# Ending the attention-phase step loops at the same step on every engine, and moving one late weight-split call into the vector step

A Trainium2 kernel in raw Bass, reviewed for correctness before it was run.

## The reference

~~~python
import numpy as np
import jax
import jax.numpy as jnp
def _softmax(x, axis=-1):
    return jax.nn.softmax(x, axis=axis)
def _gelu(x):
    return jax.nn.gelu(x, approximate=True)
def _silu(x):
    return jax.nn.silu(x)
def _sigmoid(x):
    return jax.nn.sigmoid(x)
def _layernorm(x, axis=-1, eps=1e-05):
    m = jnp.mean(x, axis=axis, keepdims=True)
    v = jnp.var(x, axis=axis, keepdims=True)
    return (x - m) / jnp.sqrt(v + eps)
def _scatter_add(tgt, idx, src, axis=0):
    return tgt.at[idx].add(src)
def _segment_sum(src, seg, n):
    return jax.ops.segment_sum(src, seg, n)
kernel_name = 'mk_xattn_ffn_d1_seqx_r4_268c5f'
def setup_inputs(seed: int=0):
    np.random.seed(seed)
    _w = jnp.asarray
    def _rec_inputs():
        import jax
        import jax.numpy as jnp
        _rk = jax.random.key(seed)
        x = -0.0002928 + 1 * jax.random.normal(jax.random.fold_in(_rk, 1), (2, 1024, 256), jnp.float32)
        _lenS = 1024 - jax.random.randint(jax.random.fold_in(_rk, 7), (2,), 0, max(1, 1024 // 4) + 1, jnp.int32)
        _lenS2 = 77 - jax.random.randint(jax.random.fold_in(_rk, 8), (2,), 0, max(1, 77 // 4) + 1, jnp.int32)
        _ctx_1024P = jax.random.normal(jax.random.fold_in(_rk, 11), (2, 16, 256), jnp.float32)
        _ctx_1024c = jax.random.dirichlet(jax.random.fold_in(_rk, 511), 0.3 * jnp.ones((16,), jnp.float32), (2, 77))
        _ctx_1024t = jnp.einsum('bsk,bkd->bsd', _ctx_1024c, _ctx_1024P)
        _ctx_1024t = _ctx_1024t * jax.lax.rsqrt(jnp.mean(jnp.square(_ctx_1024t)) + 1e-12) * 0.953939
        ctx_1024 = -1.39393e-06 + 0.999914 * (_ctx_1024t + 0.3 * jax.random.normal(jax.random.fold_in(_rk, 611), (2, 77, 256), jnp.float32))
        _validS = jnp.arange(1024)[None, :] < _lenS[:, None]
        _validS2 = jnp.arange(77)[None, :] < _lenS2[:, None]
        _causal = jnp.tril(jnp.ones((1024, 1024), dtype=bool))
        mask_BxSxS2_bk1 = jnp.broadcast_to(_validS2[:, None, :], (2, 1024, 77))
        return (x, ctx_1024, mask_BxSxS2_bk1)
    x, ctx_1024, mask_BxSxS2_bk1 = _rec_inputs()
    def _L0_xattn_setup():
        import jax, jax.numpy as jnp
        import numpy as np
        DIM = 256
        HEADS = 16
        DIM_HEAD = 64
        INNER = HEADS * DIM_HEAD
        B, N = (2, 512)
        key = jax.random.key(seed)
        ks = jax.random.split(key, 8)
        q = jax.random.normal(ks[0], (B, N, DIM), dtype=jnp.float32)
        k = jax.random.normal(ks[1], (B, N, DIM), dtype=jnp.float32)
        v = jax.random.normal(ks[2], (B, N, DIM), dtype=jnp.float32)
        causal = jnp.triu(jnp.ones((N, N), dtype=jnp.bool_), k=1)
        mask = jnp.broadcast_to(causal, (B, N, N))
        s = 0.02
        Wq = jax.random.normal(ks[3], (DIM, INNER), dtype=jnp.float32) * s
        Wk = jax.random.normal(ks[4], (DIM, INNER), dtype=jnp.float32) * s
        Wv = jax.random.normal(ks[5], (DIM, INNER), dtype=jnp.float32) * s
        Wo = jax.random.normal(ks[6], (INNER, DIM), dtype=jnp.float32) * s
        bo = jnp.zeros((DIM,), dtype=jnp.float32)
        return {'q': q, 'k': k, 'v': v, 'mask': mask, 'Wq': Wq, 'Wk': Wk, 'Wv': Wv, 'Wo': Wo, 'bo': bo}
    _L0_xattn_all = _L0_xattn_setup()
    _L0_xattn_in = {k: v for k, v in _L0_xattn_all.items() if k in ('Wq', 'Wk', 'Wv', 'Wo', 'bo')}
    del _L0_xattn_all
    def _L0_ffn_setup():
        import jax, jax.numpy as jnp
        import numpy as np
        TOP_K = 2
        ROUTE_SCALE = 1.0
        EPS = 1e-20
        key = jax.random.key(seed)
        ks = jax.random.split(key, 8)
        dim, hid, E, X = (256, 704, 8, 1)
        std = 0.02
        x = jax.random.normal(ks[0], (2, 512, dim), dtype=jnp.float32)
        w1 = jax.random.normal(ks[1], (E, hid, dim), dtype=jnp.float32) * std
        w2 = jax.random.normal(ks[2], (E, dim, hid), dtype=jnp.float32) * std
        w3 = jax.random.normal(ks[3], (E, hid, dim), dtype=jnp.float32) * std
        new_w1 = jax.random.normal(ks[4], (X, hid, dim), dtype=jnp.float32) * std
        new_w2 = jnp.zeros((X, dim, hid), dtype=jnp.float32)
        new_w3 = jax.random.normal(ks[5], (X, hid, dim), dtype=jnp.float32) * std
        gate_weight = jax.random.normal(ks[6], (E, dim), dtype=jnp.float32) * std
        new_gate_weight = jax.random.normal(ks[7], (X, dim), dtype=jnp.float32) * std
        gate_bias = jnp.zeros((X,), dtype=jnp.float32)
        return dict(x=x, w1=w1, w2=w2, w3=w3, new_w1=new_w1, new_w2=new_w2, new_w3=new_w3, gate_weight=gate_weight, new_gate_weight=new_gate_weight, gate_bias=gate_bias)
    _L0_ffn_all = _L0_ffn_setup()
    _L0_ffn_in = {k: v for k, v in _L0_ffn_all.items() if k in ('w1', 'w2', 'w3', 'new_w1', 'new_w2', 'new_w3', 'gate_weight', 'new_gate_weight', 'gate_bias')}
    del _L0_ffn_all
    return {'x': x, 'ctx_1024': ctx_1024, 'mask_BxSxS2_bk1': mask_BxSxS2_bk1, 'L0_xattn_Wq': _L0_xattn_in['Wq'], 'L0_xattn_Wk': _L0_xattn_in['Wk'], 'L0_xattn_Wv': _L0_xattn_in['Wv'], 'L0_xattn_Wo': _L0_xattn_in['Wo'], 'L0_xattn_bo': _L0_xattn_in['bo'], 'L0_ffn_w1': _L0_ffn_in['w1'], 'L0_ffn_w2': _L0_ffn_in['w2'], 'L0_ffn_w3': _L0_ffn_in['w3'], 'L0_ffn_new_w1': _L0_ffn_in['new_w1'], 'L0_ffn_new_w2': _L0_ffn_in['new_w2'], 'L0_ffn_new_w3': _L0_ffn_in['new_w3'], 'L0_ffn_gate_weight': _L0_ffn_in['gate_weight'], 'L0_ffn_new_gate_weight': _L0_ffn_in['new_gate_weight'], 'L0_ffn_gate_bias': _L0_ffn_in['gate_bias']}
def reference(x, ctx_1024, mask_BxSxS2_bk1, L0_xattn_Wq, L0_xattn_Wk, L0_xattn_Wv, L0_xattn_Wo, L0_xattn_bo, L0_ffn_w1, L0_ffn_w2, L0_ffn_w3, L0_ffn_new_w1, L0_ffn_new_w2, L0_ffn_new_w3, L0_ffn_gate_weight, L0_ffn_new_gate_weight, L0_ffn_gate_bias):
    import jax
    import jax.numpy as jnp
    def _L0_xattn_ref(q, k, v, mask, Wq, Wk, Wv, Wo, bo):
        import jax, jax.numpy as jnp
        import numpy as np
        DIM = 256
        HEADS = 16
        DIM_HEAD = 64
        INNER = HEADS * DIM_HEAD
        B, N = (2, 512)
        h, d = (HEADS, DIM_HEAD)
        scale = d ** (-0.5)
        b, n, _ = q.shape
        def heads_split(x):
            return x.reshape(b, -1, h, d).transpose(0, 2, 1, 3)
        qh = heads_split(q @ Wq)
        kh = heads_split(k @ Wk)
        vh = heads_split(v @ Wv)
        dots = jnp.einsum('bhid,bhjd->bhij', qh, kh) * scale
        mask_value = -jnp.finfo(dots.dtype).max
        dots = jnp.where(mask[:, None, :, :], mask_value, dots)
        attn = jax.nn.softmax(dots, axis=-1)
        out = jnp.einsum('bhij,bhjd->bhid', attn, vh)
        out = out.transpose(0, 2, 1, 3).reshape(b, n, h * d)
        out = out @ Wo + bo
        return out
    def _L0_ffn_ref(x, w1, w2, w3, new_w1, new_w2, new_w3, gate_weight, new_gate_weight, gate_bias):
        import jax, jax.numpy as jnp
        import numpy as np
        TOP_K = 2
        ROUTE_SCALE = 1.0
        EPS = 1e-20
        bs, slen, dim = x.shape
        x_flat = x.reshape(-1, dim)
        ew1 = jnp.concatenate([w1, new_w1], axis=0)
        ew2 = jnp.concatenate([w2, new_w2], axis=0)
        ew3 = jnp.concatenate([w3, new_w3], axis=0)
        gate = jnp.concatenate([gate_weight, new_gate_weight], axis=0)
        e_orig = w1.shape[0]
        e_tot = gate.shape[0]
        bias = jnp.concatenate([jnp.zeros((e_orig,), x.dtype), gate_bias])
        scores = jax.nn.sigmoid((x_flat @ gate.T + bias).astype(jnp.float32))
        top_scores, selected = jax.lax.top_k(scores, TOP_K)
        top_scores = top_scores / (jnp.sum(top_scores, axis=-1, keepdims=True) + EPS)
        top_scores = top_scores * ROUTE_SCALE
        onehot = jax.nn.one_hot(selected, e_tot, dtype=jnp.float32)
        cw = jnp.einsum('tk,tke->te', top_scores, onehot)
        out = jnp.zeros_like(x_flat)
        for e in range(e_tot):
            h = jax.nn.silu(x_flat @ ew1[e].T) * (x_flat @ ew3[e].T)
            out = out + cw[:, e:e + 1] * (h @ ew2[e].T)
        return out.reshape(bs, slen, dim)
    x = x + _L0_xattn_ref(_layernorm(x, axis=-1), ctx_1024, ctx_1024, mask_BxSxS2_bk1, L0_xattn_Wq, L0_xattn_Wk, L0_xattn_Wv, L0_xattn_Wo, L0_xattn_bo)
    x = x + _L0_ffn_ref(_layernorm(x, axis=-1), L0_ffn_w1, L0_ffn_w2, L0_ffn_w3, L0_ffn_new_w1, L0_ffn_new_w2, L0_ffn_new_w3, L0_ffn_gate_weight, L0_ffn_new_gate_weight, L0_ffn_gate_bias)
    return x
_drawn_inputs = setup_inputs
def setup_inputs(seed=0):
    import zlib
    import numpy as np
    out = dict(_drawn_inputs(seed))
    spreads = {'L0_xattn_bo': (0.0, 0.1), 'L0_ffn_new_w2': (0.0, 0.273)}
    factors = {'L0_xattn_Wq': 6.908,
     'L0_xattn_Wk': 6.908,
     'L0_ffn_w1': 2.95,
     'L0_ffn_w2': 2.789,
     'L0_ffn_w3': 2.767}
    for name, (base, spread) in spreads.items():
        noise = np.random.default_rng([zlib.crc32(name.encode()), seed]).standard_normal(out[name].shape)
        drawn = base * np.exp(spread * noise) if base else spread * noise
        out[name] = jnp.asarray(drawn.astype(out[name].dtype))
    for name, factor in factors.items():
        out[name] = (out[name] * factor).astype(out[name].dtype)
    return out
~~~

## The kernel before

This version failed with a data race:

~~~text
RaceCondition: Single-core race (core 0)
WRITE(xn2_rows) without proper synchronization with prior op WRITE(xn2_rows) that updates xn2_late1 to 48, but this WRITE only waited on xn2_late1 >= 32. Both are SDMA packets (numbered per (queue, engine) ring, over the whole run, in the order their producers registered them): prior is packets on HWDGE queue of SP (qSPDynamicHW) engines 0,1,2,3,4,5,6,7,8,9,10,11,12,13,14,15 (#108 on engine 0); current is packets on HWDGE queue of SP (qSPDynamicHW) engines 0,1,2,3,4,5,6,7,8,9,10,11,12,13,14,15 (#109 on engine 0): same ring (engine 0), but no packet from #108 up to (not including) #109 carries  [cut]
Prior Instruction I-248 :  SP DMACopy wait:S[xn2_ok]>=16 out=[dt.float32@xn2_rows_set+491520:[[256, 128], [1, 256]]] in=[dt.float32@work_set+6400:[[9332, 128], [1, 256]]] queue=qSPDynamicHW mode=Copy oob_is_err=True cce_op=AluOpType.bypass single_packet=False ant_dge_precooked=True  update:S[xn2_late1]+=16
Current Instruction I-250 :  SP DMACopy wait:S[xn2_ok]>=16 out=[dt.float32@xn2_rows_set+491520:[[256, 128], [1, 256]]] in=[dt.float32@work_set+6400:[[9332, 128], [1, 256]]] queue=qSPDynamicHW mode=Copy oob_is_err=True cce_op=AluOpType.bypass single_packet=False ant_dge_precooked=True  update:S[xn2_late1]+=16
~~~

Parts that the change does not touch are left out, as marked.

~~~python
from contextlib import ExitStack
import numpy as np
import concourse.bass as bass
from concourse import mybir
F32, F16, BF16 = mybir.dt.float32, mybir.dt.float16, mybir.dt.bfloat16
I32, U32, U8 = mybir.dt.int32, mybir.dt.uint32, mybir.dt.uint8
ALU = mybir.AluOpType
ACT = mybir.ActivationFunctionType
AX = mybir.AxisListType
P = 128
B, N, D = 2, 1024, 256
T = B * N
J = 77
HEADS, DH = 16, 64
INNER = HEADS * DH
HJ = HEADS * J
HJP = 1280
NCH = HJP // P
PAIRS = HEADS // 2
PJ = 2 * J
KD = D // P
E9 = 9
HID = 704
HC = 6
HB = 2 * HID // P
HCUT = HID // P * P
NT = T // P
TPB = NT // B
NF = (2 * T - E9) // P + E9
TR = T + P
W13C = KD * 2 * HID
WC = W13C + HC * D
EARLY = 7
SLOTS = 3
# ... lines 35 to 37 left out
FAR = 65536.0
QC = WC // 4
SC_H = [6, 6, 4]
LN_EPS = 1e-5
SP_P, SP_B, SP_W = 1024.0, 64.0, 64.0
MASKED = -3.0e38
Z_ONE = 16.635532
C_ID, C_TRI, C_IOTA, C_REV, C_LT, C_TOK, C_P = 0, 128, 256, 384, 393, 474, 490
C_ALL = 491
# ... lines 47 to 49 left out
def build(nc, x, ctxT, mask, wq, wk, wv, wo, bo, wt, gate, gbias, consts, out):
    with ExitStack() as ctx:
        def sb(name, shape, dt):
            return ctx.enter_context(nc.sbuf_tensor(name, shape, dt))
        def sem(name):
            return ctx.enter_context(nc.semaphore(name))
# ... lines 56 to 58 left out
        xn2_rows = nc.dram_tensor("xn2_rows", [TR, D], F32, kind="Internal").ap()
# ... lines 60 to 77 left out
        WORK = 37328
        work = sb("work", [P, WORK], mybir.dt.uint8)
        ps = ctx.enter_context(nc.psum_tensor("ps", [P, 8, 512], F32))
# ... lines 81 to 87 left out
        LATE = EARLY * 2 * WC
# ... lines 89 to 104 left out
        b_hi, o = lview(o, [B, NCH, D], F16)
        assert o <= (E9 - EARLY) * 2 * WC * 2, o
        o = 2 * WC * 2
        vhot1, o = lview(o, [2 * K1, P], F16)
# ... lines 109 to 122 left out
        ROUTE = o
# ... lines 124 to 126 left out
        ROUTE_END = o
# ... lines 128 to 178 left out
        R = {}
# ... lines 180 to 230 left out
        A_FIRST, A_LAST, W_STEP = -2, NT + LAG_G, 2
# ... lines 232 to 235 left out
        F_FIRST, F_LAST = -3, NF + 5
        Y_BANKS = (7, 4)
        def onf(s, lag):
            return 0 <= s - lag < NF
        def on_w(n):
            return W_STEP <= n < W_STEP + 2 * EARLY
        def w_chunk(c, plane):
            off = (c // 4) * 2 * WC + plane * WC + (c % 4) * QC
# ... lines 244 to 255 left out
        K_BANKS, A_BANKS, V_BANKS, B_BANKS = (0, 1, 6, 7), (2, 3, 4, 5, 0, 1), (3, 4, 5, 6), (3, 4, 5, 6)
        RANK_BANK, ID_BANK, CW_BANK = (0, 5), (1, 6), (3, 6)
        A_TURN = 6
        B_CUTS = (0, 4, NCH)
        X_FIRST = 4
        def out_bank(i):
            return 6 if i < NT - 1 else 2
        def rank_of(ph):
            n = (K1 if ph == 0 else NT) + 1
            return ps[:, RANK_BANK[ph], 0:n * E9].rearrange("p (i e) -> p i e", e=E9)
        def map_of(ph):
            if ph == 0:
                return [ps[:, ID_BANK[0], 0:NF1]] + [ps[:, CW_BANK[0], v * NF1:(v + 1) * NF1] for v in range(2)]
            return [ps[:, ID_BANK[1], v * NF2:(v + 1) * NF2] for v in range(3)]
        block = ctx.enter_context(nc.Block())
        @block.sync
        def _(sp):
            half = INNER // 2
            sp.dma_start(ctx_sb, ctxT.rearrange("(k p) j -> p k j", p=P)).then_inc(ctx_in, 16)
            for g in range(2):
                sp.dma_start(wk_sb[:, :, g * half:(g + 1) * half],
                             wk[:, g * half:(g + 1) * half].rearrange("(k p) n -> p k n", p=P)).then_inc(wk_in[g], 16)
            sp.dma_start(mask32, mask).then_inc(mask_in, 16)
            for g in range(2):
                sp.dma_start(wq_sb[:, 4 * g:4 * g + 4],
                             wq[g * half:(g + 1) * half].rearrange("(m p) n -> p m n", p=P)).then_inc(wq_in[g], 16)
            x_tiles = x.rearrange("(i p) d -> p i d", p=P)
            sp.dma_start(x_all[:, 0:X_FIRST], x_tiles[:, 0:X_FIRST]).then_inc(xall_in[0], 16)
            sp.dma_start(con[:], consts).then_inc(con_in, 16)
            sp.wait_ge(zero_ok, 1)
            sp.dma_start(acc[T:TR, :], xnb[:, 0]).then_inc(zero_out, 16)
            sp.dma_start(xn2_rows[T:TR, :], xnb[:, 0]).then_inc(zero_out, 16)
            sp.dma_start(wv_sb, wv.rearrange("(k p) n -> p k n", p=P)).then_inc(wv_in, 16)
            for g in range(2):
                sp.dma_start(wo_sb[:, 4 * g:4 * g + 4],
                             wo[g * half:(g + 1) * half].rearrange("(m p) n -> p m n", p=P)).then_inc(wo_in[g], 16)
            sp.dma_start(x_all[:, X_FIRST:], x_tiles[:, X_FIRST:]).then_inc(xall_in[1], 16)
            sp.dma_start(bo_b[:], bo.partition_broadcast(P)).then_inc(bc_in, 16)
            sp.dma_start(gb_b[:], gbias.partition_broadcast(P)).then_inc(bc_in, 16)
            sp.dma_start(gate_sb[:], gate.rearrange("(k p) e -> p k e", p=P)).then_inc(bc_in, 16)
            def load_w(c):
                at_least(sp, w_lo_ok, c - SLOTS + 1)
                sp.dma_start(stage[:, c % SLOTS, :], wt[c // 4, :, c % 4 * QC:(c % 4 + 1) * QC]).then_inc(w_in[c % SLOTS], 16)
            def load_x(i):
                at_least(sp, xn_ok, i - 1)
                sp.dma_start(xbuf[:, i % 2], xv[i]).then_inc(x_in[i % 2], 16)
            def load_xr(i):
                at_least(sp, x1_ok, i - 1)
                sp.dma_start(xrb[:, i % 2], xv[i]).then_inc(xr_in[i % 2], 16)
            def store_x1(i):
                sp.wait_ge(x1_ok, i + 1)
                sp.dma_start(acc[i * P:(i + 1) * P, :], x1b[:, i % 2]).then_inc(x1_out[i % 2], 16)
            def store_xn2(i):
                sp.wait_ge(xn2_ok, i + 1)
                landed = xn2_out[i % 2] if i < K1 else xn2_late[i % 2]
                sp.dma_start(xn2_rows[i * P:(i + 1) * P, :], xn2b[:, i % 2]).then_inc(landed, 16)
            def step(n):
                if on(n, -2) and n >= 0:
                    load_x(n + 2)
                if on(n, LAG_X1 + 1):
                    store_x1(n - LAG_X1 - 1)
                if on(n, LAG_G):
                    store_xn2(n - LAG_G)
                if on(n, 1):
                    load_xr(n - 1)
                if on_w(n) or n == W_STEP + 2 * EARLY:
                    load_w(2 * (n - W_STEP) + 1)
                if on_w(n + 1) or on_w(n):
                    load_w(2 * (n + 1 - W_STEP))
            for n in range(A_LAST):
                step(n)
            store_xn2(NT - 1)
            load_w(4 * EARLY + 3)
            def turn_hidden(t):
                at_least(sp, w2_mm, t - 1)
                sp.wait_ge(hl_ok, t + 1)
                sp.dma_start_transpose(out=ht[:, t % 2], in_=hs[:, t % 2]).then_inc(ht_in[t % 2], 16)
            def turn_tokens(t):
                at_least(sp, w13_mm, 4 * (t - 1))
                sp.wait_ge(fxl_ok, t + 1)
                sp.dma_start_transpose(out=xt[:, t % 2], in_=xs[:, t % 2]).then_inc(xt_in[t % 2], 16)
            def fstep(n):
                if n == -2:
                    sp.wait_ge(out_mm, NT)
                if n == 1:
                    sp.wait_ge(x1_ok, NT)
                    for k in range(2):
                        sp.wait_ge(x1_out[k], 16 * NT // 2)
                if onf(n, 1):
                    turn_hidden(n - 1)
                if onf(n, -2):
                    turn_tokens(n + 2)
                if n == -1:
                    load_w(4 * E9 - 4)
                    load_w(4 * E9 - 3)
                if n == 0:
                    load_w(4 * E9 - 2)
                if n == 2:
                    load_w(4 * E9 - 1)
            for n in range(F_FIRST, F_LAST):
                fstep(n)
            for k in range(2):
                sp.wait_ge(s_out[k], 16 * (NF // 2))
        @block.tensor
        def _(pe):
            def head_values(w, m, bank):
                for k in range(KD):
                    mm = pe.matmul(ps[:, bank, 0:B * J], w[:, k, m * P:(m + 1) * P], ctx_sb[:, k, :],
                                   start=(k == 0), stop=(k == KD - 1))
                mm.then_inc(kv_mm, 1)
            def key_side(m0, m1):
                for m in range(m0, m1):
                    pe.wait_ge(k_ok, PAIRS if m >= 2 else m + 1)
                    pe.wait_ge(wq_in[m // 4], 16)
                    at_least(pe, a_lo_ok, 2 * m - 4)
                    for k in range(KD):
                        for r in range(2):
                            rows = slice(r * DH, (r + 1) * DH)
                            mm = pe.matmul(ps[:, A_BANKS[2 * (m % 3) + r], k * B * J:(k + 1) * B * J],
                                           wq_sb[rows, m, k * P:(k + 1) * P], kt[rows, m, :], start=(k == 0),
                                           stop=(k == KD - 1), skip_group_check=True)
                            if k == KD - 1:
                                mm.then_inc(a_mm, 1)
            def value_side():
                pe.wait_ge(wv_in, 16)
                for m in range(PAIRS):
                    for r in range(2):
                        at_least(pe, v_half[r], m - 3)
                    head_values(wv_sb, m, V_BANKS[m % 4])
            def make_b(c0, c1):
                for c in range(c0, c1):
                    at_least(pe, b_lo_ok, c - 3)
                    pairs = chunk_pairs(c)
                    pe.wait_ge(wo_in[pairs[-1] // 4], 16)
                    for r in range(2):
                        pe.wait_ge(v_half[r], PAIRS)
                    for b in range(B):
                        for m in pairs:
                            mm = pe.matmul(b_bank(c)[:, b], vz[:, m % 2, b, c * P:(c + 1) * P], wo_sb[:, m, :],
                                           start=(b == 0 and m == pairs[0]), stop=(b == B - 1 and m == pairs[-1]),
                                           skip_group_check=True)
# ... lines 397 to 468 left out
                pe.matmul(rank, trib[:], s16.rearrange("p i e -> p (i e)"), start=True, stop=False, skip_group_check=True)
                for i in range(n):
                    mm = pe.matmul(rank[:, (i + 1) * E9:].rearrange("p (i e) -> p i e", e=E9), onesb[:],
                                   s16[:, i, :].unsqueeze(1).to_broadcast([P, n - i, E9]), start=False, stop=(i == n - 1),
                                   skip_group_check=True)
                mm.then_inc(rank_mm, 1)
            def first_ids():
                for q in range(2 * K1):
                    pe.wait_ge(v1_ok, q // K1 + 1)
                    mm = pe.matmul(map_of(0)[0], vhot1[:, q, :], R["u1"][:, q // K1, q % K1, 0, :],
                                   start=(q == 0), stop=(q == 2 * K1 - 1))
                mm.then_inc(map_mm, 1)
            def first_weights():
                pe.wait_ge(u1_ok, 1)
                for q in range(2 * K1):
                    mm = pe.matmul(ps[:, CW_BANK[0], 0:2 * NF1], vhot1[:, q, :],
                                   R["u1"][:, q // K1, q % K1, 1:3, :].rearrange("p v t -> p (v t)"),
                                   start=(q == 0), stop=(q == 2 * K1 - 1))
                mm.then_inc(map_mm, 1)
            def second_map():
                for q in range(2 * NT):
                    pe.wait_ge(v2_ok, q // 8 + 1)
                    hot = vhot2a[:, q, :] if q < V2 else vhot2b[:, q - V2, :]
                    mm = pe.matmul(ps[:, ID_BANK[1], 0:3 * NF2], hot, u2[:, q // NT, q % NT].rearrange("p v t -> p (v t)"),
                                   start=(q == 0), stop=(q == 2 * NT - 1))
                mm.then_inc(map_mm, 1)
            def step(n):
                if n == LAG_OUT:
                    pe.wait_ge(b_lo_ok, NCH)
                if n == NT - 1:
                    gate_turn(n - LAG_G)
                if on(n, LAG_OUT):
                    prob_turn(n - LAG_OUT)
                if n in (0, 1):
                    scores(n)
                    if n == 0:
                        value_side()
                    norm_turn(n + 1)
                    make_b(*B_CUTS[n:n + 2])
                elif on(n, -1):
                    norm_turn(n + 1)
                if on(n, 0) and n not in (0, 1):
                    scores(n)
                if n == LAG_G:
                    pe.wait_ge(bc_in, 48)
                if n == NT - 1:
                    gate_logits(n - LAG_G)
                elif on(n, LAG_G):
                    if n != NT + 1:
                        gate_turn(n - LAG_G)
                if n == NT:
                    ranks(0)
                if on(n, LAG_OUT):
                    project(n - LAG_OUT)
                if n == NT + 1:
                    gate_turn(n - LAG_G)
                if on(n, LAG_G) and n != NT - 1:
                    gate_logits(n - LAG_G)
                if n == NT + 1:
                    first_ids()
            pe.wait_ge(con_in, 16)
            for n in range(A_FIRST, 0):
                step(n)
            key_side(A_TURN, PAIRS)
            pe.wait_ge(a_lo_ok, HEADS)
            pe.wait_ge(setup, 1)
            pe.wait_ge(mask_ok, 1)
            for n in range(A_LAST):
                step(n)
            step(A_LAST)
            first_weights()
            def weights(off, n):
                return w_all[:, bass.ds(off, n)]
            def up(t, wbase, after_gates):
                pe.wait_ge(xt_in[t % 2], (t // 2) * 16 + 16)
                half = HID // 2
                for c in range(4):
                    if c < 2:
                        at_least(pe, silu_ok, 2 * t + (c - 1))
                    else:
                        at_least(pe, h_ok, 2 * t + (c - 3))
                    for k in range(KD):
                        for n, (block, pl) in enumerate(((k, 0), (KD + k, 0), (k, 1))):
                            off = pl * WC + k * 2 * HID + c * half
                            mm = pe.matmul(ps[:, c, 0:half], xt[:, t % 2, block, :], weights(wbase + off, half),
                                           start=(k == 0 and n == 0), stop=(k == KD - 1 and n == 2))
                    mm.then_inc(w13_mm, 1)
                    if c == 1:
                        after_gates()
            def down(t, wbase):
                at_least(pe, y_ok, t - 1)
                pe.wait_ge(ht_in[t % 2], (t // 2) * 16 + 16)
                for c in range(HC):
                    terms = ((c, 0), (HC + c, 0), (c, 1)) if c < HC - 1 else ((c, 0), (c, 1))
                    for n, (block, pl) in enumerate(terms):
                        mm = pe.matmul(ps[:, Y_BANKS[t % 2], 0:D], ht[:, t % 2, block, :],
                                       weights(wbase + (pl * WC + W13C + c * D), D),
                                       start=(c == 0 and n == 0), stop=(c == HC - 1 and n == 1))
                mm.then_inc(w2_mm, 1)
            def expert(t):
                pe.wait_ge(eid_ok, 1 if t < NF1 else 2)
                return pe.value_load(eid[0:1, t:t + 1], min_val=0, max_val=E9 - 1)
            pe.wait_ge(x1_ok, NT)
            pe.wait_ge(lg_ok, NT)
            pe.wait_ge(tab_ok, 1)
            eids = {0: expert(0)}
            def next_expert(t):
                if t < NF:
                    eids[t] = expert(t)
            for s in range(NF + 2):
                if s < NF:
                    if s < 8:
                        pe.wait_ge(w_lo_ok, eids[s] * 4 + 4)
                    elif s == 8:
                        pe.wait_ge(w_lo_ok, 4 * E9)
                    up(s, eids[s] * (2 * WC), lambda: next_expert(s + 1))
                if s == 2:
                    ranks(1)
                if s == 10:
                    second_map()
                if s >= 2:
                    down(s - 2, eids.pop(s - 2) * (2 * WC))
        @block.scalar
        def _(act):
            def a_high(h):
                act.wait_ge(a_mm, h + 1)
                act.activation(a_hi[:, :, :, h * J:(h + 1) * J],
                               ps[:, A_BANKS[h % 6], 0:KD * B * J].rearrange("p (k b j) -> p k b j", k=KD, b=B),
                               ACT.Copy).then_inc(a_hi_ok, 1)
            def v_even(m):
                rows, j0 = slice(0, DH), m * PJ
                act.wait_ge(kv_mm, PAIRS + m + 1)
                act.activation(vz[rows, m % 2, :, j0:j0 + J],
                               ps[rows, V_BANKS[m % 4], 0:B * J].rearrange("p (b j) -> p b j", b=B),
                               ACT.Copy).then_inc(v_half[0], 1)
            for m in range(PAIRS):
                act.wait_ge(kv_mm, m + 1)
                act.activation(kt[:, m, :], ps[:, K_BANKS[m % 4], 0:B * J], ACT.Copy).then_inc(k_ok, 1)
            for h in range(2 * A_TURN):
                a_high(h)
            def b_high(c0, c1):
                for c in range(c0, c1):
                    act.wait_ge(b_mm, c + 1)
                    act.activation(b_hi[:, :, c, :], b_bank(c), ACT.Copy, scale=SP_B).then_inc(b_hi_ok, 1)
            def w_high(c):
                act.wait_ge(w_in[c % SLOTS], c // SLOTS * 16 + 16)
                act.activation(stage[:, c % SLOTS, :], stage[:, c % SLOTS, :], ACT.Copy, scale=SP_W).then_inc(w_sc_ok, 1)
                act.wait_ge(w_sc_ok, c + 1)
                act.activation(w_chunk(c, 0), stage[:, c % SLOTS, :], ACT.Copy).then_inc(w_hi_ok, 1)
            def w_direct(c):
                act.wait_ge(w_in[c % SLOTS], c // SLOTS * 16 + 16)
                act.activation(w_chunk(c, 0), stage[:, c % SLOTS, :], ACT.Copy, scale=SP_W).then_inc(w_hi_ok, 1)
            def x_high(i):
                act.wait_ge(xt_mm, i + 1)
                at_least(act, sc_mm, 3 * (i - 1))
                act.activation(x_h[:, i % 2], ps[:, 7, 0:D].rearrange("p (k t) -> p k t", k=KD), ACT.Copy).then_inc(xh_ok, 1)
            def exp(i):
                act.wait_ge(sub_ok, 3 * i + 3)
                act.activation(ebuf[i % 2][:, 0:HJ], ebuf[i % 2][:, 0:HJ], ACT.Exp, scale=DH ** -0.5).then_inc(exp_ok, 1)
            def p_high(i):
                at_least(act, out_mm, i)
                for g, (c0, c1) in enumerate(((0, 4), (4, 8), (8, 10))):
                    act.wait_ge(pt_mm, 3 * i + g + 1)
                    act.activation(pt_h[:, c0:c1, :], ps[:, 3 + g, 0:(c1 - c0) * P].rearrange("p (c t) -> p c t", t=P),
                                   ACT.Copy, scale=SP_P).then_inc(ph_ok, 1)
            def gate_copy(i):
                act.wait_ge(xn2t_mm, i + 1)
                at_least(act, gate_mm, i)
                act.activation(xn2t, ps[:, 7, 0:D].rearrange("p (k t) -> p k t", k=KD), ACT.Copy).then_inc(xn2t_ok, 1)
            def sigmoids(ph):
                lo, hi = (0, K1) if ph == 0 else (K1, NT)
                act.wait_ge(top_ok, ph + 1)
                act.activation(R["sgm"][:, :, lo:hi], R["m"][:, :, lo:hi], ACT.Sigmoid).then_inc(sig_ok, 1)
            def step(n):
                if on(n, LAG_OUT):
                    p_high(n - LAG_OUT)
                if n == 0:
                    act.wait_ge(vz_ok, 1)
                    for m in range(4):
                        v_even(m)
                    exp(n)
                    for m in range(4, PAIRS):
                        v_even(m)
                if on(n, -1):
                    x_high(n + 1)
                if n == -1:
                    for h in range(2 * A_TURN, HEADS):
                        a_high(h)
                if n == W_STEP:
                    act.wait_ge(stat1_ok, 2)
                if n == W_STEP + 2:
                    act.wait_ge(b_mm, NCH)
                if on_w(n):
                    w_high(2 * (n - W_STEP))
                if on(n, LAG_G):
                    gate_copy(n - LAG_G)
                if n == 0:
                    b_high(*B_CUTS[0:2])
                elif on(n, 0):
                    exp(n)
                if on_w(n):
                    w_high(2 * (n - W_STEP) + 1)
                if n == 1:
                    b_high(*B_CUTS[1:3])
                if n == NT:
                    act.wait_ge(sc_mm, 3 * NT)
                if NT <= n < NT + 3:
                    w_direct(4 * EARLY + n - NT)
                if n == NT + 2:
                    sigmoids(0)
            for n in range(A_FIRST, A_LAST + 1):
                step(n)
            def fx_high(t):
                at_least(act, xt_in[t % 2], (t // 2) * 16)
                act.wait_ge(g_in[t % 2], (t // 2) * 16 + 16)
                act.activation(xs[:, t % 2, 0:D], xg[:, t % 2], ACT.Copy).then_inc(fxh_ok, 1)
            def silu(t):
                at_least(act, hl_ok, t - 1)
                for c in range(2):
                    act.wait_ge(w13_mm, 4 * t + c + 1)
                    act.activation(sg[:, t % 2, c * HID // 2:(c + 1) * HID // 2], ps[:, c, 0:HID // 2], ACT.Silu,
                                   scale=1.0 / SP_W).then_inc(silu_ok, 1)
            def h_high(t):
                at_least(act, ht_in[t % 2], (t // 2) * 16)
                act.wait_ge(h_ok, 2 * t + 2)
                act.activation(hs[:, t % 2, 0:HID], sg[:, t % 2], ACT.Copy).then_inc(hh_ok, 1)
            def fstep(n):
                if onf(n, 1):
                    h_high(n - 1)
                if onf(n, -2):
                    fx_high(n + 2)
                if n == -1:
                    w_direct(4 * EARLY + 3)
                    act.wait_ge(out_mm, NT)
                    act.wait_ge(map_mm, 2)
                if n == 4:
                    w_direct(4 * E9 - 1)
                if onf(n, 0):
                    silu(n)
                if n == 1:
                    w_direct(4 * E9 - 4)
                if n == 2:
                    w_direct(4 * E9 - 3)
                    w_direct(4 * E9 - 2)
                    sigmoids(1)
            for n in range(F_FIRST, F_LAST):
                fstep(n)
        @block.vector
        def _(dve):
            dve.memset(onesb[:], 1.0)
            dve.memset(xnb[:, 0], 0.0).then_inc(zero_ok, 1)
            dve.memset(ebuf[0][:, HJ:HJP], 0.0)
            dve.memset(ebuf[1][:, HJ:HJP], 0.0)
            dve.memset(mhalf[:], -0.5)
            dve.memset(eps[:], LN_EPS).then_inc(cpy, 1)
            def v_odd(m):
                rows, j0 = slice(DH, P), m * PJ + J
                dve.wait_ge(kv_mm, PAIRS + m + 1)
                dve.tensor_copy(vz[rows, m % 2, :, j0:j0 + J],
                                ps[rows, V_BANKS[m % 4], 0:B * J].rearrange("p (b j) -> p b j", b=B)).then_inc(v_half[1], 1)
            def b_low(c0, c1):
                for c in range(c0, c1):
                    dve.wait_ge(b_hi_ok, c + 1)
                    dve.scalar_tensor_tensor(out=b_lo[:, :, c, :], in0=b_bank(c), scalar=SP_B, in1=b_hi[:, :, c, :],
                                             op0=ALU.mult, op1=ALU.subtract).then_inc(b_lo_ok, 1)
            def stats1_of(i):
                dve.bn_stats(st_all[:, i * 6:(i + 1) * 6], x_all[:, i, :]).then_inc(stats1, 1)
            def aggregate1(i0, i1):
                for i in range(i0, i1):
                    dve.wait_ge(stats1, i + 1)
                    ins = dve.bn_aggr(mv_all[:, i, :], st_all[:, i * 6:(i + 1) * 6])
                ins.then_inc(stat1_ok, 1)
            def a_low(h0, h1):
                for h in range(h0, h1):
                    dve.wait_ge(a_hi_ok, h + 1)
                    src = ps[:, A_BANKS[h % 6], 0:KD * B * J].rearrange("p (k b j) -> p k b j", k=KD, b=B)
                    dve.tensor_tensor(a_lo[:, :, :, h * J:(h + 1) * J], src, a_hi[:, :, :, h * J:(h + 1) * J],
                                      ALU.subtract).then_inc(a_lo_ok, 1)
            a_low(0, 4)
            dve.wait_ge(xall_in[0], 16)
# ... lines 749 to 817 left out
            def logits(i):
                dve.wait_ge(gate_mm, i + 1)
                dve.tensor_tensor(lg[:, i, :], ps[:, 7, D:D + E9], gb_b[:], ALU.add).then_inc(lg_ok, 1)
            def w_rest(c):
                dve.wait_ge(w_lo_ok, c)
                dve.wait_ge(w_hi_ok, c + 1)
# ... lines 824 to 946 left out
            def second_rows(g):
                hot = vhot2a[:, 8 * g:8 * g + 8, :] if 8 * g < V2 else vhot2b[:, 8 * g - V2:8 * g + 8 - V2, :]
                pf = r["pf"].rearrange("p k i -> p (k i)")[:, 8 * g:8 * g + 8]
                row_hot(hot, pf, 8).then_inc(v2_ok, 1)
            def first_routing():
                dve.wait_ge(pt_mm, 3 * (NT - 1))
                dve.wait_ge(xt_mm, NT)
                for k in range(2):
                    dve.tensor_copy(r["val"][:, 0, k], con[:, C_TOK:C_TOK + NT])
                dve.memset(r["s16a"][:, K1, :], 0.0)
                dve.memset(r["s16b"][:, NT, :], 0.0)
                top_two(0)
            def step(n):
                if on(n, 1):
                    sums(n - 1)
                if n == NT:
                    first_routing()
                    residual(n - LAG_X1)
                    stats(n - LAG_X1)
                if on(n, LAG_OUT):
                    p_low(n - LAG_OUT)
                if on(n, -1) and n not in (0, 1):
                    x_low(n + 1)
                if n == NT:
                    aggregate(n - LAG_X1)
                    first_slots()
                if n == NT + 1:
                    logits(n - 1 - LAG_G)
                    first_rows()
                if n == NT + 2:
                    w_rest(4 * EARLY)
                if on(n, LAG_X1) and n != NT:
                    residual(n - LAG_X1)
                if on(n, 0):
                    maxima(n)
                if on(n, LAG_X1) and n != NT:
                    stats(n - LAG_X1)
                if n == NT + 1:
                    rows_of(0)
                if on(n, 0):
                    shift(n)
                if on(n, LAG_X1) and n != NT:
                    aggregate(n - LAG_X1)
                if n == 0:
                    dve.wait_ge(vz_ok, 1)
                    for m in range(PAIRS):
                        v_odd(m)
                if n in (0, 1):
                    x_low(n + 1)
                if n == X_FIRST - 2:
                    dve.wait_ge(rstd1, 4)
                if on(n, -2):
                    normalise(n + 2)
                if n == NT + 3:
                    w_rest(4 * EARLY + 1)
                if on(n, LAG_XN2):
                    normalise2(n - LAG_XN2)
                if n == 0:
                    dve.wait_ge(xall_in[1], 16)
                    for i in range(X_FIRST, NT // 2 + 2):
                        stats1_of(i)
                    b_low(*B_CUTS[0:2])
                if n == 1:
                    b_low(B_CUTS[1], B_CUTS[1] + 2)
                    for i in range(NT // 2 + 2, NT):
                        stats1_of(i)
                    aggregate1(X_FIRST, NT)
                    b_low(B_CUTS[1] + 2, NCH)
                    dve.wait_ge(bc_in, 48)
                if on(n, LAG_G) and n != NT:
                    logits(n - LAG_G)
            a_low(4 + X_FIRST, 2 * A_TURN - 2)
            dve.wait_ge(zero_out, 32)
            dve.wait_ge(rstd1, 2)
            step(A_FIRST)
            a_low(2 * A_TURN - 2, 2 * A_TURN)
            step(A_FIRST + 1)
            a_low(2 * A_TURN, HEADS)
            for n in range(A_LAST):
                step(n)
            w_rest(4 * EARLY + 2)
            step(A_LAST)
            def first_shares():
                shares(0)
                link(tile_value(r["u1"][:, :, :, 1, :], ueq1, 1, K1, NF1))
                tile_value(r["u1"][:, :, :, 2, :], ueq1, 2, K1, NF1).then_inc(u1_ok, 1)
            first_shares()
            def fx_low(t):
                dve.wait_ge(fxh_ok, t + 1)
                dve.tensor_tensor(xs[:, t % 2, D:2 * D], xg[:, t % 2], xs[:, t % 2, 0:D], ALU.subtract).then_inc(fxl_ok, 1)
            def hidden(t):
                for c in range(2):
                    cols = slice(c * HID // 2, (c + 1) * HID // 2)
                    dve.wait_ge(silu_ok, 2 * t + c + 1)
                    dve.wait_ge(w13_mm, 4 * t + c + 3)
                    dve.scalar_tensor_tensor(out=sg[:, t % 2, cols], in0=ps[:, 2 + c, 0:HID // 2], scalar=1.0 / SP_W,
                                             in1=sg[:, t % 2, cols], op0=ALU.mult, op1=ALU.mult).then_inc(h_ok, 1)
            def h_low(t):
                dve.wait_ge(hh_ok, t + 1)
                dve.tensor_tensor(hs[:, t % 2, HID:HC * P], sg[:, t % 2, HCUT:HID], hs[:, t % 2, HCUT:HID], ALU.subtract)
                dve.tensor_tensor(hs[:, t % 2, HC * P:HB * P], sg[:, t % 2, 0:HCUT], hs[:, t % 2, 0:HCUT],
                                  ALU.subtract).then_inc(hl_ok, 1)
            def weigh(t):
                dve.wait_ge(w2_mm, t + 1)
                at_least(dve, s_out[t % 2], (t // 2) * 16)
                dve.tensor_scalar(yb[:, t % 2], ps[:, Y_BANKS[t % 2], 0:D], cw_all[:, t:t + 1], None, ALU.mult).then_inc(y_ok, 1)
            def fstep(n):
                if onf(n, 1):
                    h_low(n - 1)
                if n == 3:
                    for k in range(2):
                        dve.wait_ge(x1_out[k], 16 * NT // 2)
                    stored(dve, NT - 2)
                    stored(dve, NT - 1)
                if onf(n, 3):
                    weigh(n - 3)
                if onf(n, -2):
                    fx_low(n + 2)
                if n == -1:
                    tile_weights(0)
                    w_rest(4 * EARLY + 3)
                if n == 4:
                    w_rest(4 * E9 - 1)
                if onf(n, 0):
                    hidden(n)
                if n == 0:
                    top_two(1)
                if n == 1:
                    w_rest(4 * E9 - 4)
                if n == 2:
                    w_rest(4 * E9 - 3)
                    w_rest(4 * E9 - 2)
                if n == 3:
                    second_counts()
                    shares(1)
                if n == 4:
                    second_slots()
                if n == 5:
                    link(tile_hot(r["ueq2"], NT, NF2))
                    tile_value(u2[:, :, :, 0, :], r["ueq2"], 0, NT, NF2)
                if n == 6:
                    for v in range(1, 3):
                        tile_value(u2[:, :, :, v, :], r["ueq2"], v, NT, NF2)
                if n in (7, 8):
                    for g in range(2):
                        second_rows(2 * (n - 7) + g)
                if n == 10:
                    rows_of(1)
                if n == 11:
                    tile_weights(1)
            for n in range(F_FIRST, F_LAST):
                fstep(n)
        @block.gpsimd
        def _(pool):
# ... lines 1101 to 1120 left out
            def rstd(i):
# ... lines 1122 to 1124 left out
                pool.tensor_tensor(rstd2[:, i % 2], ve2[:, i % 2], mhalf[:, 0:1], ALU.pow).then_inc(rstd_ok, 1)
            def step(n):
                if n == 2:
                    pool.wait_ge(bc_in, 48)
# ... lines 1129 to 1138 left out
                if on(n, LAG_X1):
                    rstd(n - LAG_X1)
            for n in range(A_FIRST, A_LAST):
                step(n)
            pool.wait_ge(idx_ok, 1)
            pool.wait_ge(zero_out, 32)
# ... lines 1145 to 1184 left out
def kernel(**inputs):
# ... lines 1186 to 1210 left out
    for name, v in arrays.items():
        v = np.ascontiguousarray(v)
        ins["in_" + name] = v
        args.append(nc.dram_tensor("in_" + name, v.shape, mybir.dt.from_np(v.dtype), kind="ExternalInput").ap())
    out = nc.dram_tensor("out_rows", (TR, D), F32, kind="ExternalOutput").ap()
# ... lines 1216 to 1219 left out
~~~

## The change

The attention phase is software-pipelined: every engine walks a shared step counter, and `A_LAST = NT + LAG_G` now covers the last gate stage. The tails written by hand after the loops (`store_xn2(NT - 1)` on the sync engine, `step(A_LAST)` on tensor and vector, the `A_LAST + 1` bound on scalar) are dropped, so each tile's work is issued once. The low half of weight chunk `4 * EARLY + 2`, which stood between the vector loop and its tail, becomes a special case at `n == NT + 4`.

~~~diff
--- before.py
+++ after.py
@@ -323,9 +323,8 @@
                 if on_w(n + 1) or on_w(n):
                     load_w(2 * (n + 1 - W_STEP))
             for n in range(A_LAST):
                 step(n)
-            store_xn2(NT - 1)
             load_w(4 * EARLY + 3)
             def turn_hidden(t):
                 at_least(sp, w2_mm, t - 1)
                 sp.wait_ge(hl_ok, t + 1)
@@ -534,9 +533,8 @@
             pe.wait_ge(setup, 1)
             pe.wait_ge(mask_ok, 1)
             for n in range(A_LAST):
                 step(n)
-            step(A_LAST)
             first_weights()
             def weights(off, n):
                 return w_all[:, bass.ds(off, n)]
             def up(t, wbase, after_gates):
@@ -675,9 +673,9 @@
                 if NT <= n < NT + 3:
                     w_direct(4 * EARLY + n - NT)
                 if n == NT + 2:
                     sigmoids(0)
-            for n in range(A_FIRST, A_LAST + 1):
+            for n in range(A_FIRST, A_LAST):
                 step(n)
             def fx_high(t):
                 at_least(act, xt_in[t % 2], (t // 2) * 16)
                 act.wait_ge(g_in[t % 2], (t // 2) * 16 + 16)
@@ -1012,8 +1010,10 @@
                         stats1_of(i)
                     aggregate1(X_FIRST, NT)
                     b_low(B_CUTS[1] + 2, NCH)
                     dve.wait_ge(bc_in, 48)
+                if n == NT + 4:
+                    w_rest(4 * EARLY + 2)
                 if on(n, LAG_G) and n != NT:
                     logits(n - LAG_G)
             a_low(4 + X_FIRST, 2 * A_TURN - 2)
             dve.wait_ge(zero_out, 32)
@@ -1023,10 +1023,8 @@
             step(A_FIRST + 1)
             a_low(2 * A_TURN, HEADS)
             for n in range(A_LAST):
                 step(n)
-            w_rest(4 * EARLY + 2)
-            step(A_LAST)
             def first_shares():
                 shares(0)
                 link(tile_value(r["u1"][:, :, :, 1, :], ueq1, 1, K1, NF1))
                 tile_value(r["u1"][:, :, :, 2, :], ueq1, 2, K1, NF1).then_inc(u1_ok, 1)
~~~

## The check

The check is the build for the chip, then a run in the instruction-level simulator with its race detector on. The run must end, and the outputs must be finite and agree with the reference within bounds. The ways it can end:

A. it passes
B. a data race: two accesses to the same memory (SBUF, PSUM or DRAM) that nothing orders, a PSUM bank conflict among them
C. a semaphore race: a wait that different increments can meet, or an increment or clear that is not ordered with a wait and can change what the wait sees
D. deadlock or hang: instructions wait on each other for ever, whether the build finds the cycle, the simulator stops, or the run times out
E. NaN or inf turns up in an output or on the way
F. wrong values: finite, but they differ from the reference by more than the check allows
G. a read of memory that was never written or still holds another tile's data, or an access out of bounds
H. the build refuses the kernel: no space, an operand or instruction that the hardware rules do not allow, or a check of the builder such as low-precision accumulation
I. the chip stops the program with an error

## The review, before the run

**Reported race.** Float offset 491520 is row 1920, which is tile 15. `on(n, LAG_G)` already calls `store_xn2(15)` at n = A_LAST-1, and the removed line called it again. Both stores sat on one ring with no wait between them. The Trainium skill (DMA: Bandwidth & Descriptors) says that sharing a ring does not order two writes.

The report's ring numbers fit this reading. The sync engine issues 17 setup DMAs, 14 `load_x`, 16 `store_x1`, 15 earlier `store_xn2`, 16 `load_xr` and 30 `load_w`. That is 108, so the first store of tile 15 is #108 counting from zero. After the change it is the only store of tile 15.

**Semaphore counts.** The old report has the first store of tile 15 taking `xn2_late1` to 48. That means odd tiles 11, 13 and 15, so K1 is 10 or 11. With the duplicate gone, the final value is 48, one increment of 16 per tile. No surplus is left for a later wait to meet early.

**Removed steps.** At n = NT+LAG_G, `on(n, LAG_G)` is false, and so is every shorter lag. The tensor specials stop at NT+1 and the scalar specials at NT+2. Dropping `step(A_LAST)` therefore removes no work, provided LAG_G is at least 5.

**Is `n == NT + 4` reached?** This needs LAG_G >= 5, and the value is not shown. `first_routing` at n = NT needs logits for K1 tiles, and tiles up to 15-LAG_G are done by then, so LAG_G <= 16-K1. K1 = 11 with LAG_G = 5 fits exactly, and K1 = 10 with LAG_G = 6 also reaches step 20. The old layout had `w_rest(29)` at NT+3 inside the loop and `w_rest(30)` after it, which fits as well. With LAG_G = 4, `w_rest(30)` would never run and `w_lo_ok` would stick at 30.

**Order of `w_rest(30)`.** It now precedes `logits(15)`. It waits for `w_lo_ok` 30, from `w_rest(29)` in step 19, and `w_hi_ok` 31, from the scalar engine's `w_direct(30)` in step 18. Neither depends on logits of tile 15, so no cycle forms. The tensor engine's `lg_ok >= NT` wait and `first_shares` still come later.

**Overlaid memory.** Chunk 30 lies in expert 7's region, over the attention operands. The scalar engine waits `sc_mm >= 3 * NT` before `w_direct(28)`, and the vector write follows through `w_hi_ok`. Expert 8's chunks stay behind the `out_mm` and `map_mm` waits.

**Stage slots.** Loads 31, 32 and 33 need `w_lo_ok` 29, 30 and 31, which are met after `w_rest` of 28, 29 and 30. The sync engine's `load_w(31)` comes straight after its loop and waits on the vector engine's step 18 only.

**Least trusted place.** The sync block loads even chunks 0 to 28 and odd chunks 1 to 29, then 31 to 35. Chunk 30 is not among them, yet `w_direct(30)` needs `w_in[0] >= 176`, the eleventh load of slot 0. Without that load the scalar engine stops at step 18.

The old race could have hidden such a hang, because `xn2_ok` can reach 16 first. The scalar block has no DMA, so the load must stand in the gpsimd lines not shown. That engine apparently also produces the early low halves. Separate bounds on the even and odd loads, plus an explicit `4 * EARLY + 3`, suggest that chunk 30 was deliberately placed elsewhere.

**PSUM and numerics.** Banks, matmul groups and precision splits are unchanged. `logits(15)` still reads bank 7 before the feed-forward uses it, held by `lg_ok`. Shapes and dtypes are untouched.

Everything after the old stop is unproven by the last run.

A 73%, B 6%, C 3%, D 12%, E 1%, F 2%, G 1%, H 1%, I 1%.

Forecast: A.

## The result

The version deadlocked.

~~~text
DeadlockException: Deadlock detected!
simulate(): machine quiescent with 17 timeline(s) still parked — deadlock:
  core 0 I-11769: parked on SemWait { wait: SyncWait { sync_type: semaphore, id: 130, ant_name: Some("w_in0"), wait_mode: sem_ge_imm, wait_value: Some(176), wait_reg: None }, receive_overhead_ns: 8 }
  core 0 I-11771: parked on DeviceAcquire { device: Engine { engine: Activation, component: WAIT_STAGE }, role: OTHER, parts: DeviceParts { mask: 65535, mode: 0 } }
  core 0 I-11773: parked on DeviceAcquire { device: Engine { engine: Activation, component: WAIT_STAGE }, role: OTHER, parts: DeviceParts { mask: 65535, mode: 0 } }
  core 0 I-13163: parked on SemWait { wait: SyncWait { sync_type: semaphore, id: 170, ant_name: Some("gate_mm"), wait_mode: sem_ge_imm, wait_value: Some(15), wait_reg: None }, receive_overhead_ns: 7 }
  core 0 I-13165: parked on DeviceAcquire { device: Engine { engine: DVE, component: WAIT_STAGE }, role: OTHER, parts: DeviceParts { mask: 65535, mode: 0 } }
  core 0 I-14086: parked on SemWait { wait: SyncWait { sync_type: semaphore, id: 191, ant_name: Some("fxl_ok"), wait_mode: sem_ge_imm, wait_value: Some(1), wait_reg: None }, receive_overhead_ns: 8 }
  core 0 I-15701: parked on DeviceAcquire { device: Engine { engine: Activation, component: WAIT_STAGE }, role: OTHER, parts: DeviceParts { mask: 65535, mode: 0 } }
  core 0 I-2138: parked on DeviceAcquire { device: Engine { engine: PE, component: WAIT_STAGE }, role: OTHER, parts: DeviceParts { mask: 65535, mode: 0 } }
  core 0 I-2138: parked on SemWait { wait: SyncWait { sync_type: semaphore, id: 169, ant_name: Some("xn2t_ok"), wait_mode: sem_ge_imm, wait_value: Some(15), wait_reg: None }, receive_overhead_ns: 29 }
  core 0 I-2139: parked on DeviceAcquire { device: Engine { engine: PE, component: WAIT_STAGE }, role: OTHER, parts: DeviceParts { mask: 65535, mode: 0 } }
  core 0 I-2142: parked on DeviceAcquire { device: Engine { engine: PE, component: WAIT_STAGE }, role: OTHER, parts: DeviceParts { mask: 65535, mode: 0 } }
  core 0 I-253: parked on SemWait { wait: SyncWait { sync_type: semaphore, id: 191, ant_name: Some("fxl_ok"), wait_mode: sem_ge_imm, wait_value: Some(1), wait_reg: None }, receive_overhead_ns: 0 }
  Core 0: ACT waits for SP, SP waits for DVE, DVE waits for PE, PE waits for ACT.
  Core 0: ACT is stuck at I-11769 (Activation, kernel.py:618): w_in0 (Sem130) is 160 and must be >= 176. SP I-259 (DMACopy, kernel.py:298) would add 16, but comes 3 instructions after I-253, where SP is stuck.
[cut]
~~~

## The repair

A later version passed the same check. Against the failing version:

~~~diff
--- before.py
+++ after.py
@@ -312,21 +312,21 @@
             def step(n):
                 if on(n, -2) and n >= 0:
                     load_x(n + 2)
                 if on(n, LAG_X1 + 1):
                     store_x1(n - LAG_X1 - 1)
                 if on(n, LAG_G):
                     store_xn2(n - LAG_G)
                 if on(n, 1):
                     load_xr(n - 1)
-                if on_w(n) or n == W_STEP + 2 * EARLY:
+                if W_STEP <= n <= NT:
                     load_w(2 * (n - W_STEP) + 1)
-                if on_w(n + 1) or on_w(n):
+                if W_STEP <= n + 1 <= NT + 1:
                     load_w(2 * (n + 1 - W_STEP))
             for n in range(A_LAST):
                 step(n)
             load_w(4 * EARLY + 3)
             def turn_hidden(t):
                 at_least(sp, w2_mm, t - 1)
                 sp.wait_ge(hl_ok, t + 1)
                 sp.dma_start_transpose(out=ht[:, t % 2], in_=hs[:, t % 2]).then_inc(ht_in[t % 2], 16)
             def turn_tokens(t):
~~~

## Why

**Fault.** No printed line issues the load of weight chunk 30, and neither the message nor the repair points to one among the lines left out. The scalar engine waits for that load all the same.

In the sync step, odd chunks load under `if on_w(n) or n == W_STEP + 2 * EARLY:`. With `W_STEP` 2 and `EARLY` 7 this holds for n = 2 to 16, which gives chunks 1 to 29. Even chunks load under `if on_w(n + 1) or on_w(n):`, which holds for n = 1 to 15 and gives chunks 0 to 28. Chunk 30 would need n = 16, and both terms are false there. After the loop come `load_w(4 * EARLY + 3)`, chunk 31, and in `fstep` chunks 32 to 35.

**Arithmetic of the message.** Slot 0 receives chunks 0, 3, ..., 27. That is ten loads of 16, or 160. `w_direct(30)`, at n = NT+2 = 18, waits for 30 // 3 * 16 + 16 = 176. The message says `w_in0 (Sem130) is 160 and must be >= 176`. No `w_high` call asks for 176, because those stop at chunk 27.

**The cycle in code order.**
- Scalar stands at `w_direct(30)` in step 18. `gate_copy(14)` comes after it.
- Tensor waits for `xn2t_ok` 15, which `gate_copy(14)` would supply.
- Vector waits for `gate_mm` 15, in `logits(14)`. `fx_low(0)` comes later in its code.
- Sync stands at I-253 on `fxl_ok` 1, the wait of `turn_tokens(0)` in `fstep(-2)`. `fx_low(0)` would supply it.
- I-259 comes later on sync. By slot and order it is `load_w(33)` in `fstep(-1)`, the next load into slot 0.

I-259 is merely the next increment of `w_in0`, not the right one. It would bring chunk 33's data, and it waits for `w_lo_ok` 31, so for `w_rest(30)`. The root is the missing load, not the order of the engines.

The trace also fixes `LAG_G`. Step 18 runs `gate_copy(18 - LAG_G)` before `w_direct(30)`, yet `xn2t_ok` is short of 15, so `LAG_G` is at least 5. With 6 or more, `gate_copy(13)` would come after scalar's stop in step 18, so vector would have parked before `logits(14)`. So it is 5, and the moved `n == NT + 4` call would be reached at step 20.

**Relation to the change.** The diff leaves the load conditions alone, so the gap was there before. The earlier run ended at the duplicate `store_xn2(15)`. In the present run sync passed its one store of tile 15 and reached I-253, so that store does not depend on the stalled work. Whether the earlier version would have hung without the race is not run, but its load lines were the same.

**Repair.** `if W_STEP <= n + 1 <= NT + 1:` holds for n = 1 to 16 and adds `load_w(30)` at n = 16. It waits for `w_lo_ok` 28, the release of chunk 27 from slot 0. `w_in0` then reaches 176, and chunk 33 later brings the 192 that `w_direct(33)` needs. This is a cure: the missing data is loaded and counted.

The other changed line, `if W_STEP <= n <= NT:`, selects n = 2 to 16 exactly as before, since NT is 16. It has no effect on the fault.

**Not settled.** The list of parked instructions is cut, and the role of I-14086, also parked on `fxl_ok`, is not shown.

## On a chip

Yes, by the code: the scalar engine would wait for a semaphore value that cannot come, and the tensor, vector and sync engines would stop behind it. The Trainium skill (Debugging Trainium Hangs) lists unsatisfiable semaphore waits among the causes of kernel hangs and says that such a run ends in an execution timeout. No chip run is shown.

## The review in hindsight

The review found the cause and forecast A. It listed the sync loads, noted that chunk 30 "is not among them", computed the wait as 176, and said that without the load the scalar engine stops at step 18. It also saw that the race could have hidden such a hang. D got 12%.

The wrong step was "so the load must stand in the gpsimd lines not shown", backed by "suggest that chunk 30 was deliberately placed elsewhere". That assumed a correct program and read the gap as design. The contents of lines left out could not be checked, but the printed lines already spoke against it.

`load_w` is a local function of the sync block, and all 35 visible loads go through it, before and after chunk 30. The odd condition had been widened by `or n == W_STEP + 2 * EARLY`, so it reached chunk 29, while the even condition had no matching term for n = 16. `load_w(4 * EARLY + 3)` directly after the loop reads as the chunk that follows 30. One missing number in a row of 36, at the edge of a loop condition, fits an off-by-one better than a separate loader.

The other checks held: the duplicate store was gone, the order of `w_rest(30)` made no cycle, and `LAG_G` = 5 was among the values it allowed.

## What to carry to other kernels

When one index range is spread over several loop conditions and hand-written tails, write out every index that each issues and compare the set with what the consumers wait for. A hole in the producers is a fault until a line that fills it has been found. A run that stopped at an earlier error says nothing of later waits, so count those again even where the edit does not touch them. In a deadlock report, check that the increment named as missing is the one the waiter needs: with rotating slots it can belong to a later item.
